# A change to a kernel

A Trainium2 kernel in raw Bass. Each change is traced through the code before it is run; then its result is given, and at the end why.

## The inputs

From the reference program:

~~~python
kernel_name = 'mk_prb_d2_jaxref_r8_5c1fb0'
~~~

The reference program's inputs, by name, type and shape:

~~~text
L0_attn_x: float32 [16, 256, 128]
L0_attn_q_w: float32 [128, 128]
L0_attn_q_b: float32 [128]
L0_attn_k_w: float32 [128, 128]
L0_attn_k_b: float32 [128]
L0_attn_v_w: float32 [128, 128]
L0_attn_v_b: float32 [128]
L0_attn_out_w: float32 [128, 128]
L0_attn_out_b: float32 [128]
L0_attn_proj: float32 [32, 8]
L0_attn_gamma: float32 [128]
L0_attn_beta: float32 [128]
L0_ffn_wqkv: float32 [2, 128, 1536]
L0_ffn_q_scale: float32 [2, 64]
L0_ffn_k_scale: float32 [2, 64]
L0_ffn_wo: float32 [2, 512, 128]
L0_ffn_ln_g: float32 [2, 128]
L0_ffn_ln_b: float32 [2, 128]
L0_ffn_w1: float32 [2, 128, 682]
L0_ffn_b1: float32 [2, 682]
L0_ffn_w2: float32 [2, 341, 128]
L0_ffn_b2: float32 [2, 128]
L1_attn_Wk: float32 [128, 128]
L1_attn_bk: float32 [128]
L1_attn_Wq: float32 [128, 128]
L1_attn_bq: float32 [128]
L1_attn_Wv: float32 [128, 128]
L1_attn_bv: float32 [128]
L1_attn_Wo: float32 [128, 128]
L1_attn_bo: float32 [128]
L1_ffn_Wr: float32 [128, 8]
L1_ffn_rb: float32 [8]
L1_ffn_W1: float32 [8, 128, 256]
L1_ffn_W2: float32 [8, 256, 128]
L1_ffn_W3: float32 [8, 128, 256]
L1_ffn_Ws1: float32 [128, 256]
L1_ffn_Ws2: float32 [256, 128]
L1_ffn_Ws3: float32 [128, 256]
~~~

## The kernel

This version passes the check below. Parts that the changes do not touch are left out, as marked.

~~~python
from contextlib import ExitStack
import numpy as np
import concourse.bass as bass
from concourse import mybir
ALU = mybir.AluOpType
ACT = mybir.ActivationFunctionType
AX = mybir.AxisListType
F32 = mybir.dt.float32
BF16 = mybir.dt.bfloat16
I32 = mybir.dt.int32
P = 128
BATCHES, SEQ, D = 16, 256, 128
G = 2
T = G * SEQ
TT = T // P
TURNS = BATCHES // G
FH, FD, FM = 16, 8, 32
LH, LD, WIN, DEPTH = 8, 64, 64, 2
INNER = LH * LD
# ... lines 20 to 22 left out
EX, EH = 8, 256
# ... lines 24 to 27 left out
COUNTS = {
    "xnT_ps": 1, "favor_qk_ps": 2, "favor_map_ps": 8, "favor_v_ps": 1, "favor_score_ps": 32,
    "favor_pv": 8, "favor_den": 2, "favor_out_ps": 1,
    "loc_raw_ps": 16, "loc_ss_ps": 4, "loc_sum_ps": 2, "loc_rT_ps": 2, "loc_rb_ps": 8, "loc_v_ps": 8,
    "loc_max_ps": 16, "loc_nmT_ps": 4, "loc_sT_ps": 32, "loc_den": 8, "loc_pv": 8, "loc_wo_ps": 4,
    "glu_mean_ps": 1, "glu_cen_ps": 1, "glu_var_ps": 2, "glu_rb_ps": 2, "glu_a_ps": 6, "glu_g_ps": 6, "glu_out_ps": 2,
    "xn2T_ps": 1, "att_qk_ps": 2, "att_v_ps": 1, "att_max_ps": 32, "att_nmT_ps": 1, "att_sT_ps": 32,
# ... lines 35 to 48 stand in the diff
    "vec_step": 1, "route_d": 1, "moe_base": 1,
    "loc_rot": 16, "favor_done": 1, "att_rest": 1, "att_part3": 1, "moe_xw": 8,
    "stack_in": 26 * 16, "nm_out": 16, "nm_in": 32,
}
def consts():
# ... lines 54 to 56 left out
    c["ident"] = np.eye(P, dtype=f)
# ... lines 58 to 65 left out
    c["winmask"] = np.concatenate([np.where(o, 0, NEG) for o in (ok0, ok1)] * G, 1).astype(b)
# ... lines 67 to 104 left out
def build(nc, w, x, out):
    with ExitStack() as ctx:
        def sb(name, shape, dt=F32):
            return ctx.enter_context(nc.sbuf_tensor(name, shape, dt))
        bank = [ctx.enter_context(nc.psum_tensor(f"bank{i}", [P, 512], F32)) for i in range(8)]
        sem = {n: ctx.enter_context(nc.semaphore(n)) for n in COUNTS}
# ... lines 111 to 117 left out
        W = {}
# ... lines 119 to 134 left out
        warm = sb("warm", [P, 1])
# ... lines 136 to 143 left out
        xnT = sb("xnT", [P, T])
        hT = sb("hT", [P, G, SEQ + 1])
# ... lines 146 to 165 left out
        xB = sb("xB", [P, T])
# ... lines 167 to 174 left out
        aqk, arest = fqs[:, 0:2, :], fqs[:, 2:4, :]
        parts = sb("parts", [P, 2, 3, T], BF16)
        more = parts[:].rearrange("p w s t -> p (w s t)").bitcast(F32)
# ... lines 178 to 188 left out
        xw = [cen[:], xB[:]]
# ... lines 190 to 197 left out
        sq4 = [lsq[:, 0, :], lsq[:, 1, :], silu[:, 0, :], silu[:, 1, :]]
        dnm = nc.dram_tensor("dnm", [2, AH, T], BF16, kind="Internal").ap()
# ... lines 200 to 212 stand in the diff
                   "route_T": "seven", "moe_g": "seven", "moe_w": "seven", "moe_u": "seven", "att_max": "seven",
                   "att_nmT": "seven", "favor_qk": "seven", "favor_v": "spare", "att_v": "acc", "att_sT": "five", "loc_pv": "norm", "loc_nmT": "rows", "favor_out": "norm"}
        turns_of = {n: 0 for n in RINGS}
        LONG = [("glu_var", 1), ("glu_rb", 1)]
        last_in, first_in, AT = {}, {}, {}
        def job(name, k, freed_by, count, ahead=0):
            ring = ("quad", "wide", "quad", "wide1")[k // 4] if name == "loc_max" else "long" if (name, k) in LONG else RING_OF[name] if name in RING_OF else "short"
            i = RINGS[ring][turns_of[ring] % len(RINGS[ring])]
            turns_of[ring] += 1
            AT[name, k] = (i, last_in[i] if i in last_in else None, ahead)
            last_in[i] = (freed_by, count, ahead, last_in[i] if i in last_in else None)
        def favor_jobs(*slot):
            if slot in FAVOR_AT:
                quad = FAVOR_AT[slot]
                if quad % 4 == 0:
                    job("favor_pv", quad // 4, "favor_att", quad // 4 + 1)
                for n in range(4 * quad, 4 * quad + 4):
# ... lines 230 to 236 left out
        for l in range(DEPTH):
            job("loc_ss", l, "loc_ss", l + 1)
            for c in range(8):
                job("loc_raw", 8 * l + c, "loc_sq", 8 * l + c + 1)
                if l == 0 and c % 4 == 1:
                    for i in range(c - 1, c + 3):
                        job("favor_map", i, "favor_phi", i + 1)
            favor_jobs(l, "raws")
            for j in range(0 if l else EARLY, TT - 1):
                job("loc_v", TT * l + j, "loc_v", TT * l + j + 1)
            job("loc_sum", l, "loc_sum", l + 1)
            job("loc_v", TT * l + TT - 1, "loc_v", TT * l + TT)
            favor_jobs(l, "sums")
# ... lines 250 to 254 left out
            for g in range(2):
                for i in range(4):
                    job("loc_max", 8 * l + 4 * g + i, "loc_mx", 8 * l + 4 * g + (i if g == 0 else (i + 1) % 4) + 1)
            job("loc_nmT", 2 * l, "loc_nmT", 2 * l + 1)
            for n in range(5):
                k = 4 * l + n
                if n == 2:
                    job("loc_nmT", 2 * l + 1, "loc_nmT", 2 * l + 2)
# ... lines 263 to 269 stand in the diff
                    job("loc_pv", k - 1, "loc_o", k)
            for b in range(G):
                job("loc_wo", 2 * l + b, "loc_x", 2 * l + b + 1)
            if l == 0:
                favor_jobs(l, "mean")
                job("glu_mean", l, "glu_cen", l + 1)
                job("glu_var", l, "glu_var", l + 1)
                favor_jobs(l, "var")
                job("glu_rb", l, "glu_hn", l + 1)
                favor_jobs(l, "gain")
                for c in range(3):
                    job("glu_g", 3 * l + c, "glu_gate", 3 * l + c + 1)
                    job("glu_a", 3 * l + c, "glu_hid", 3 * l + c + 1)
            else:
                job("glu_cen", 0, "glu_sq", 2)
                for c in range(3):
# ... lines 286 to 288 left out
                        job("glu_var", 1, "glu_var", 2)
# ... lines 290 to 303 stand in the diff
            for pair in MAX_AT[q][part] if q in MAX_AT else ():
# ... lines 305 to 324 left out
        job("favor_qk", 0, "favor_qk", 1, ahead=1)
# ... lines 326 to 333 left out
        def bank_of(name, k=0):
            return bank[AT[name, k][0]]
        def counters(eng, it):
            def now(name, count):
                return COUNTS[name] * (it + 1) + count
            def prior(name, count=None):
                return COUNTS[name] * it + (COUNTS[name] if count is None else count)
            def freed(name, k=0):
                i, before, ahead = AT[name, k]
                by, count, turn, held = before if before else last_in[i]
                if turn and before and it + 1 == TURNS and not ahead:
                    by, count, turn, held = held
                turn += it - ahead - (0 if before else 1)
                return sem[by], max(COUNTS[by] * (turn + 1) + count, 1)
            return now, prior, freed
        @block.sync
        def _(sp):
            for n in COUNTS:
                sp.sem_inc(sem[n], COUNTS[n])
# ... lines 353 to 357 left out
            for it in range(TURNS):
                now, prior, freed = counters(sp, it)
                if it + 1 < TURNS:
                    sp.wait_ge(sem["x_kept"], now("x_kept", 1))
# ... lines 362 to 368 left out
                for level, ready in enumerate(("att_part1", "att_part2", "att_part3")):
                    sp.wait_ge(sem[ready], now(ready, 1))
                    for w_, st_, g in PLACES[level]:
                        for odd in range(2):
                            r0 = 64 * odd + AD * g
                            sp.dma_start(st_[r0:r0 + AD, :, :],
                                         parts[64 * odd:64 * odd + 64, w_, level, :]).then_inc(sem["stack_in"], 16)
# ... lines 376 to 385 left out
            sp.wait_ge(stored, 16 * (TURNS + 1))
        N_LOADS = len(W)
        @block.gpsimd
        def _(pool):
            pool.wait_ge(loaded, 16 * N_LOADS)
            nc.gpsimd.memset(hT[:], 0.0).then_inc(started, 1)
# ... lines 392 to 400 left out
            for it in range(TURNS):
                now, prior, freed = counters(pool, it)
                def rotate(l):
                    for p, (qk, g) in enumerate(PAIRS):
                        m, c = 4 * l + p, 4 * qk + 2 * g
                        pool.wait_ge(sem["loc_c"], now("loc_c", 2 * m + 2))
                        nc.gpsimd.tensor_tensor(lc[:, c, :], lc[:, c, :], lsb[2 * (m % 2)],
                                                ALU.subtract).then_inc(sem["loc_rot"], 1)
# ... lines 409 to 413 left out
                pool.wait_ge(sem["result"], prior("result"))
# ... lines 415 to 428 stand in the diff
            pe.wait_ge(loaded, 16 * N_LOADS)
# ... lines 430 to 448 left out
            I = W["ident"]
# ... lines 450 to 453 left out
            def turn_input(it):
                now, prior, freed = counters(pe, it)
                pe.wait_ge(*freed("xnT"))
                pe.wait_ge(sem["xn"], now("xn", 1))
                transpose4(bank_of("xnT"), xn, "xnT_ps")
            def favor_query(it, i):
                now, prior, freed = counters(pe, it)
                pe.wait_ge(sem["xnT"], now("xnT", 1))
# ... lines 462 to 475 stand in the diff
                o = bank_of("favor_v")
                for j in range(TT):
                    last = mm(o[:, j * P:(j + 1) * P], xnT[:, j * P:(j + 1) * P], W["fw"][:, 2, :],
                              start=True, stop=True)
                last.then_inc(sem["favor_v_ps"], 1)
            def att_project(it, b):
# ... lines 482 to 487 left out
                                  W["aw"][:, 3 + side, :], start=False, stop=(side == 1), skip_group_check=True)
# ... lines 489 to 495 stand in the diff
            favor_values(0)
            for it in range(TURNS):
                now, prior, freed = counters(pe, it)
                def favor_map(w_):
                    pe.wait_ge(sem["favor_sq"], now("favor_sq", w_ + 1))
# ... lines 501 to 509 left out
                def favor_score(quad):
                    b, c = divmod(quad, 4)
                    t = b * SEQ
                    if quad == 0:
                        pe.wait_ge(sem["favor_phi"], now("favor_phi", 8))
                    for k in range(4):
                        pe.wait_ge(*freed("favor_score", 4 * quad + k))
# ... lines 517 to 524 left out
                def favor_pv(quad):
                    b, c = divmod(quad, 4)
                    if c == 0:
                        pe.wait_ge(*freed("favor_pv", b))
                        pe.wait_ge(sem["favor_v"], now("favor_v", 1))
                    o = bank_of("favor_pv", b)
                    pe.wait_ge(sem["favor_p"], now("favor_p", 4 * quad + 4))
                    side = c // 2 * SEQ
                    for kt, (p0, q0) in enumerate(((0, 0), (SEQ, P))):
                        for k in range(4):
                            last = mm(o[32 * k:32 * k + 32, side + q0:side + SEQ], avz[:, 2 * b + kt, 4 * c + k, :],
                                      fpt[(4 * quad + k) % 8][:, p0:p0 + SEQ - q0],
                                      start=(c == 0 and kt == 0), stop=(c == 3 and kt == 1), skip_group_check=True)
                    last.then_inc(sem["favor_pv"], 1)
                def favor_den(b):
                    pe.wait_ge(sem["favor_sums"], now("favor_sums", b + 1))
                    mm(bank_of("favor_pv", b)[:], W["den"][:], heads[:, b, :], start=True, stop=True).then_inc(
                        sem["favor_den"], 1)
                def favor_heads(*slot):
                    if slot in FAVOR_AT:
                        favor_score(FAVOR_AT[slot])
                    if slot in FAVOR_PV:
                        favor_pv(FAVOR_PV[slot])
                def favor_project():
# ... lines 549 to 551 left out
                    for j in range(TT):
                        b, t = divmod(j, 2)
# ... lines 554 to 556 left out
                                      start=(side == 0), stop=(side == 1))
# ... lines 558 to 565 stand in the diff
                        if g == 0:
                            pe.wait_ge(*freed("loc_ss", l))
# ... lines 568 to 574 left out
                    for p, (qk, g) in enumerate(PAIRS):
                        for ab in range(2):
                            n, c = 8 * l + 2 * p + ab, 4 * qk + 2 * g + ab
                            pe.wait_ge(*freed("loc_raw", n))
                            mm(bank_of("loc_raw", n)[:], W["wqkv"][:, l, c * P:(c + 1) * P], h,
# ... lines 580 to 584 left out
                        if p == 2:
                            sums(0)
                    def values(j):
                        pe.wait_ge(*freed("loc_v", TT * l + j))
                        b, t = divmod(j, 2)
                        mm(bank_of("loc_v", TT * l + j)[:], hT[:, b, t * P:(t + 1) * P],
                           W["wqkv"][:, l, 2 * INNER:3 * INNER], start=True, stop=True).then_inc(sem["loc_v_ps"], 1)
# ... lines 592 to 620 left out
                    for g in range(2):
                        k = 8 * l + 4 * g
                        for i in range(4):
                            pe.wait_ge(*freed("loc_max", k + i))
# ... lines 625 to 627 left out
                        for bt in range(TT):
                            b, t = divmod(bt, 2)
                            q0, c0 = b * SEQ + t * P, bt * P
                            for ab in range(2):
                                c = 2 * g + ab
                                for u in range(1 + t):
                                    k0, m = (b * SEQ + (u + 1) * WIN, WIN) if t else (q0, P)
                                    for i in range(4):
                                        r = slice(32 * i, 32 * i + 32)
                                        ins = mm(bank_of("loc_max", k + i)[u * WIN:u * WIN + m, c0:c0 + P],
# ... lines 638 to 641 left out
                        if g == 0:
                            favor_heads(l, "nmT")
# ... lines 644 to 651 left out
                        last.then_inc(sem["loc_nmT_ps"], 1)
                    maxima_rows(0)
# ... lines 654 to 660 stand in the diff
                        spans = ((0, 0, 192), (192, P, P))
                        for ab in range(2):
# ... lines 663 to 678 left out
                    def loc_pv(k):
                        g, b = divmod(k % 4, 2)
# ... lines 681 to 690 left out
                        pe.wait_ge(sem["loc_v"], now("loc_v", TT * (l + 1)))
# ... lines 692 to 699 left out
                    for n in range(5):
                        k = 4 * l + n
                        if n == 2:
                            maxima_rows(1)
                        if n < 4:
# ... lines 705 to 711 stand in the diff
                    for b in range(G):
                        n = 2 * l + b
                        pe.wait_ge(*freed("loc_wo", n))
                        pe.wait_ge(sem["loc_o"], now("loc_o", 4 * l + 3 + b))
# ... lines 716 to 719 left out
                    if l == 0:
# ... lines 721 to 727 stand in the diff
                        pe.wait_ge(sem["glu_sq"], now("glu_sq", l + 1))
                        for j in range(TT):
                            last = mm(o[:, j:j + 1], csq[:, j * P:(j + 1) * P], W["mean"][:, 0:1], start=True, stop=True)
                        last.then_inc(sem["glu_var_ps"], 1)
                        favor_heads(l, "var")
# ... lines 733 to 739 left out
                        favor_heads(l, "gain")
# ... lines 741 to 747 left out
                            mm(o[0:m, :], w1s[:, l, r0:r0 + m], cen[:], start=True, stop=True).then_inc(sem["glu_a_ps"], 1)
# ... lines 749 to 755 stand in the diff
                        for c, (r0, m) in enumerate(HC):
# ... lines 757 to 762 left out
                            if c == 0:
                                pe.wait_ge(*freed("glu_var", 1))
                                o = bank_of("glu_var", 1)
                                pe.wait_ge(sem["glu_sq"], now("glu_sq", 2))
                                for j in range(TT):
                                    last = mm(o[:, j:j + 1], csq[:, j * P:(j + 1) * P], W["mean"][:, 0:1],
# ... lines 769 to 784 left out
                    else:
                        for j in range(TT):
                            mm(o[:, j * P:(j + 1) * P], xB[:, j * P:(j + 1) * P], I[:], start=(j == 0), stop=False,
# ... lines 788 to 797 left out
                    if l == 0:
# ... lines 799 to 805 stand in the diff
                transpose4(o, ftm, "xn2T_ps")
# ... lines 807 to 817 left out
                pe.wait_ge(*freed("att_v"))
                o = bank_of("att_v")
                for j in range(TT):
# ... lines 821 to 826 stand in the diff
                        pe.wait_ge(*freed("moe_g", n))
# ... lines 828 to 923 left out
                def att_pv(quad):
                    b, i = divmod(quad, 4)
                    if i == 0:
                        pe.wait_ge(*freed("att_pv", b))
                        pe.wait_ge(sem["att_v"], now("att_v", 1))
                    o = bank_of("att_pv", b)
                    pe.wait_ge(sem["att_p"], now("att_p", 4 * quad + 4))
# ... lines 931 to 937 left out
                def att_den(b):
                    pe.wait_ge(sem["att_sums"], now("att_sums", b + 1))
                    mm(bank_of("att_pv", b)[:], W["den"][:], heads[:, b, :], start=True, stop=True).then_inc(
                        sem["att_den"], 1)
                for pair in range(G * AH // 2 + 2):
                    if pair < G * AH // 2:
# ... lines 944 to 950 left out
                if it + 1 < TURNS:
# ... lines 952 to 955 left out
        def _(act):
            A = nc.scalar.activation
            act.wait_ge(prep, 14)
            act.wait_ge(started, 9)
            def shifted(src, name, k):
                A(hT[0:64, :, 0:SEQ], src[0:64, :].rearrange("p (b t) -> p b t", b=G), ACT.Copy).then_inc(sem[name], 1)
                A(hT[64:P, :, 1:SEQ + 1], src[64:P, :].rearrange("p (b t) -> p b t", b=G), ACT.Copy).then_inc(sem[name], 1)
# ... lines 963 to 970 stand in the diff
                A(lv[:, j, :], bank_of("loc_v", j)[:], ACT.Copy).then_inc(sem["loc_v"], 1)
            def spread_values(name):
                z = avz[:].rearrange("p j (a s k) e -> p (j a) s k e", a=2, s=2)
                v = bank_of(name)[:].rearrange("p (x s k d) -> p x s k d", x=2 * TT, s=2, k=4)
                for s in range(2):
                    last = A(z[:, :, s, :, 16 * s:16 * s + AD], v[:, :, s], ACT.Copy)
                last.then_inc(sem[name], 1)
            def queries(it):
                now, prior, freed = counters(act, it)
                act.wait_ge(sem["att_part3"], prior("att_part3"))
                for i in range(2):
                    act.wait_ge(sem["favor_qk_ps"], now("favor_qk_ps", i + 1))
                    A(fqk[:, i, :], bank_of("favor_qk", i)[:], ACT.Identity, bias=fbias[:, i:i + 1],
                      scale=FD ** -0.5).then_inc(sem["favor_qk"], 1)
                for i in range(2):
                    act.wait_ge(sem["favor_qk"], now("favor_qk", i + 1))
                    A(fsq[:, i, :], fqk[:, i, :], ACT.Square).then_inc(sem["favor_sq"], 1)
            turn_input(0)
            for j in range(EARLY):
                early_value(0, j)
            queries(0)
            for it in range(TURNS):
                now, prior, freed = counters(act, it)
                for l in range(DEPTH):
                    for c in range(8):
# ... lines 996 to 999 left out
                        A(sq4[c % 4], bank_of("loc_raw", n)[:], ACT.Square).then_inc(sem["loc_sq"], 1)
                        if l == 0 and c % 4 == 1:
                            if c == 1:
                                act.wait_ge(sem["att_pv"], prior("att_pv"))
                            for i in range(c - 1, c + 3):
                                act.wait_ge(sem["favor_map_ps"], now("favor_map_ps", i + 1))
                                A(phi[:, i, :], bank_of("favor_map", i)[:], ACT.Exp, bias=phibias[:, 0:1]).then_inc(
                                    sem["favor_phi"], 1)
                    act.wait_ge(sem["loc_ss_ps"], now("loc_ss_ps", 2 * l + 2))
                    A(lsq[:, 0, :], bank_of("loc_ss", l)[:], ACT.Copy).then_inc(sem["loc_ss"], 1)
                    for j in range(0 if l else EARLY, TT):
                        n = TT * l + j
                        act.wait_ge(sem["loc_v_ps"], now("loc_v_ps", n + 1))
                        if l:
                            act.wait_ge(sem["loc_pv"], now("loc_pv", 4))
                        A(lv[:, j, :], bank_of("loc_v", n)[:], ACT.Copy).then_inc(sem["loc_v"], 1)
                    if l == 0:
                        act.wait_ge(sem["favor_v_ps"], now("favor_v_ps", 1))
                        act.wait_ge(sem["att_pv"], prior("att_pv"))
                        spread_values("favor_v")
                    act.wait_ge(sem["loc_rT_ps"], now("loc_rT_ps", l + 1))
                    A(lrT[:], bank_of("loc_rT", l)[0:48, 0:256].bitcast(BF16), ACT.Copy).then_inc(sem["loc_rT"], 1)
                    act.wait_ge(sem["favor_pv"], now("favor_pv", 4 * l + 4))
                    if l == 0:
                        act.wait_ge(sem["final_ps"], prior("final_ps"))
                    A(heads[:, l, :], bank_of("favor_pv", l)[:], ACT.Copy).then_inc(sem["favor_sums"], 1)
                    for k in range(16 * l, 16 * l + 16):
                        if k % 8 == 0:
                            g = k // 8 % 2
                            act.wait_ge(sem["loc_nmT_ps"], now("loc_nmT_ps", 2 * l + g + 1))
                            A(lnmT[:, g, :], bank_of("loc_nmT", 2 * l + g)[:, 0:256].bitcast(BF16), ACT.Copy).then_inc(
                                sem["loc_nmT"], 1)
                        act.wait_ge(sem["loc_sT_ps"], now("loc_sT_ps", k + 1))
# ... lines 1033 to 1042 stand in the diff
                        A(csq, cen[:], ACT.Square).then_inc(sem["glu_sq"], 1)
                        for c, (r0, m) in enumerate(HC):
# ... lines 1045 to 1048 left out
                            A(gate[0:m, n % 2, :], bank_of("glu_g", n)[0:m, :], ACT.Gelu,
                                    bias=b1s[0:m, 6 * l + 2 * c + 1:6 * l + 2 * c + 2]).then_inc(sem["glu_gate"], 1)
                    else:
                        act.wait_ge(sem["glu_cen_ps"], now("glu_cen_ps", 1))
                        A(csq, bank_of("glu_cen")[:], ACT.Square).then_inc(sem["glu_sq"], 1)
                        act.wait_ge(sem["glu_rb_ps"], now("glu_rb_ps", 2))
                        A(cen[:], bank_of("glu_rb", 1)[:], ACT.Copy).then_inc(sem["glu_gain"], 1)
                        for c, (r0, m) in enumerate(HC):
# ... lines 1057 to 1075 stand in the diff
                    act.wait_ge(sem["att_qk_ps"], now("att_qk_ps", i + 1))
                    A(aqk[:, i, :], bank_of("att_qk", i)[:], ACT.Identity, bias=apb[:, i:i + 1],
                      scale=(AD ** -0.5, 1.0)[i]).then_inc(sem["att_qk"], 1)
                act.wait_ge(sem["route_d"], now("route_d", 1))
                A(rsm[:, 4:6, :], rsm[:, 2:4, :], ACT.Exp).then_inc(sem["route_exp"], 1)
# ... lines 1081 to 1091 stand in the diff
                        if n >= 2:
                            act.wait_ge(sem["moe_h"], now("moe_h", n - 1))
                        A(silu[:, n % 2, :], bank_of("moe_g", n)[:], ACT.Silu).then_inc(sem["moe_silu"], 1)
                def widen(q):
                    act.wait_ge(sem["moe_w_ps"], now("moe_w_ps", q))
                    if q >= 3:
                        act.wait_ge(sem["moe_xw"], now("moe_xw", q - 2))
                    A(wide_w[q % 2], bank_of("moe_w", q)[:], ACT.Copy).then_inc(sem["moe_w"], 1)
# ... lines 1100 to 1106 stand in the diff
                    gates(q)
                    if q == EX:
# ... lines 1109 to 1114 stand in the diff
                    act.wait_ge(sem["att_sT_ps"], now("att_sT_ps", k + 1))
                    if k >= 8:
                        act.wait_ge(sem["att_pv"], now("att_pv", k // 4 - 1))
                    A(apr[k % 8], bank_of("att_sT", k)[:], ACT.Exp).then_inc(sem["att_p"], 1)
                    if k == 21:
                        act.wait_ge(sem["att_pv"], now("att_pv", 4))
                        act.wait_ge(sem["favor_out_ps"], now("favor_out_ps", 1))
                        A(heads[:, 0, :], bank_of("att_pv", 0)[:], ACT.Copy).then_inc(sem["att_sums"], 1)
                act.wait_ge(sem["att_pv"], now("att_pv", 8))
                A(heads[:, 1, :], bank_of("att_pv", 1)[:], ACT.Copy).then_inc(sem["att_sums"], 1)
        @block.vector
        def _(dve):
# ... lines 1127 to 1153 left out
            V.tensor_tensor(W["rows"][:, 3, :], W["rows"][:, 3, :], W["rows"][:, 6, :], ALU.add)
            for i, r in enumerate((1, 5)):
                V.tensor_tensor(W["rows"][:, r, :], bank[3][:, i * D:(i + 1) * D], W["rows"][:, r, :], ALU.add)
# ... lines 1157 to 1162 left out
            def link(ins):
                step[0] += 1
                ins.then_inc(sem["vec_step"], 1)
                dve.wait_ge(sem["vec_step"], COUNTS["vec_step"] + step[0])
# ... lines 1167 to 1180 left out
                V.tensor_copy(rt[:, 0:1], W["ident"][:, 0:1])
# ... lines 1182 to 1189 left out
            def norm(src, dst, eps):
# ... lines 1191 to 1196 left out
            def input_moments(it):
                dve.wait_ge(x_in_sem, it * 16 + 16)
                for j in range(TT):
                    ins = V.bn_stats(st_in[:, j, :], x_in[:, j, :])
                link(ins)
                V.tensor_copy(rt[:, 0:1], W["ident"][:, 0:1])
                for j in range(TT):
                    ins = V.bn_aggr(mv_in[:, j, :], st_in[:, j, :])
                link(ins)
                link(V.tensor_scalar(ra[:, TT:2 * TT], mv_in[:, :, 1], 1e-5, None, ALU.add))
# ... lines 1207 to 1225 left out
            for it in range(TURNS):
# ... lines 1227 to 1232 left out
                def favor_heads(*slot):
                    if slot in FAVOR_AT:
                        quad = FAVOR_AT[slot]
                        if quad >= 2:
                            dve.wait_ge(sem["favor_pv"], now("favor_pv", quad - 1))
# ... lines 1238 to 1241 left out
                for l in range(DEPTH):
# ... lines 1243 to 1274 left out
                    V.tensor_tensor(lr3[:, :, 2, :], rest, lr3[:, :, 1, :], ALU.subtract).then_inc(sem["loc_rs"], 1)
# ... lines 1276 to 1284 left out
                    for g in range(2):
# ... lines 1286 to 1288 left out
                            V.tensor_reduce(lmx[:, :, i, g], bank_of("loc_max", 8 * l + h)[:].rearrange("p (j k) -> p j k", j=TT),
                                            AX.X, ALU.max).then_inc(sem["loc_mx"], 1)
# ... lines 1291 to 1294 left out
                        V.scalar_tensor_tensor(lo, mx, -1.0, hi, ALU.mult, ALU.subtract).then_inc(sem["loc_nm"], 1)
                    favor_out(l)
                    for n in range(4):
                        k = 4 * l + n
                        g, b = divmod(n, 2)
                        dve.wait_ge(sem["loc_den"], now("loc_den", k + 1))
                        V.reciprocal(lrec[:, k % 2, :], bank_of("loc_den", k)[:, 0:SEQ]).then_inc(sem["loc_rec"], 1)
                        dve.wait_ge(sem["loc_rec"], now("loc_rec", k + 1))
                        dve.wait_ge(sem["loc_pv"], now("loc_pv", k + 1))
                        V.tensor_tensor(loT[:, 2 * g:2 * g + 2, b * SEQ:(b + 1) * SEQ],
                                        bank_of("loc_pv", k)[:].rearrange("p (a t) -> p a t", a=2),
                                        lrec[:, k % 2, :].unsqueeze(1).broadcast_to([P, 2, SEQ]),
                                        ALU.mult).then_inc(sem["loc_o"], 1)
                        if k == 5:
# ... lines 1309 to 1314 left out
                            if it + 1 < TURNS:
                                input_scale(it + 1)
                    for b in range(G):
                        n, t = 2 * l + b, slice(b * SEQ, (b + 1) * SEQ)
# ... lines 1319 to 1327 stand in the diff
                    favor_heads(l, "mean")
                    if l:
                        moments(res)
                        link(V.tensor_scalar(ra[:, TT:2 * TT], mv[:, :, 1], 1e-6, None, ALU.add))
                        for j in range(TT):
# ... lines 1333 to 1340 stand in the diff
                    rsqrt(2 * TT if l or it + 1 < TURNS else TT).then_inc(sem["glu_rs"], 1)
                    if l == 0 and it + 1 < TURNS:
                        dve.wait_ge(sem["glu_rs"], now("glu_rs", 1))
                        input_root()
                    favor_heads(l, "var")
                    if l:
                        dve.wait_ge(sem["glu_rs"], now("glu_rs", 2))
                        dve.wait_ge(sem["x_kept"], now("x_kept", 1))
# ... lines 1349 to 1352 left out
                    if l == 0:
                        dve.wait_ge(sem["glu_rb_ps"], now("glu_rb_ps", l + 1))
                        V.tensor_tensor(cen[:], cen[:], bank_of("glu_rb", l)[:], ALU.mult).then_inc(sem["glu_hn"], 1)
                        favor_heads(l, "gain")
                        for c, (r0, m) in enumerate(HC):
                            n = 3 * l + c
                            dve.wait_ge(sem["glu_a_ps"], now("glu_a_ps", n + 1))
                            dve.wait_ge(sem["glu_gate"], now("glu_gate", n + 1))
# ... lines 1361 to 1363 left out
                    else:
                        dve.wait_ge(sem["glu_gain"], now("glu_gain", 1))
# ... lines 1366 to 1375 left out
                        def hidden(c):
                            m = HC[c][1]
                            dve.wait_ge(sem["glu_as"], now("glu_as", c + 1))
                            dve.wait_ge(sem["glu_gate"], now("glu_gate", 4 + c))
# ... lines 1380 to 1390 left out
                    dve.wait_ge(sem["glu_out_ps"], now("glu_out_ps", l + 1))
# ... lines 1392 to 1397 stand in the diff
                wide = lambda a: a.unsqueeze(2).broadcast_to([P, TT, EX])
# ... lines 1399 to 1404 left out
                for hot in (one, two):
                    link(V.tensor_reduce(rsm[:, 0, :], choice, AX.X, ALU.max))
                    link(V.tensor_tensor(tmp, choice, wide(rsm[:, 0, :]), ALU.is_equal))
                    link(V.tensor_tensor(tmp, tmp, rank, ALU.mult))
                    link(V.tensor_reduce(rsm[:, 1, :], tmp, AX.X, ALU.max))
                    link(V.tensor_tensor(hot, rank, wide(rsm[:, 1, :]), ALU.is_equal))
# ... lines 1411 to 1416 left out
                V.tensor_tensor(rsm[:, 2, :], rsm[:, 6, :], rsm[:, 0, :], ALU.subtract)
                V.tensor_tensor(rsm[:, 3, :], rsm[:, 7, :], rsm[:, 0, :], ALU.subtract).then_inc(sem["route_d"], 1)
# ... lines 1419 to 1431 left out
                V.tensor_tensor(wf3[:, :, 2, :], rest, wf3[:, :, 1, :], ALU.subtract).then_inc(sem["route_w"], 1)
                dve.wait_ge(sem["att_part1"], now("att_part1", 1))
                V.tensor_tensor(arest, aqk, parts[:, :, 0, :], ALU.subtract).then_inc(sem["att_rest"], 1)
# ... lines 1435 to 1452 left out
                                            AX.X, ALU.max).then_inc(sem["att_mx"], 1)
# ... lines 1454 to 1458 left out
                dve.wait_ge(sem["att_mx"], now("att_mx", 32))
                link(V.tensor_scalar(anm[:, :, 0, :], amx[:], -1.0, None, ALU.mult))
                V.scalar_tensor_tensor(anm[:, :, 1, :], amx[:], -1.0, anm[:, :, 0, :], ALU.mult,
                                       ALU.subtract).then_inc(sem["att_nm"], 1)
# ... lines 1463 to 1474 left out
def kernel(**inputs):
# ... lines 1476 to 1509 left out
    wqkv = g("L0_ffn_wqkv").transpose(1, 0, 2)
# ... lines 1511 to 1546 left out
~~~

## The check

Each version is built for the chip and then run in the instruction-level simulator with its race detector on. The run must end, and the outputs must be finite and agree with the reference within bounds. A version can fail by a data race, a semaphore race, a deadlock, NaN or inf, wrong values, a read of memory that it has not written, or a refusal by the build. The simulator fills memory that was never written with NaN and refuses most reads of bytes that still belong to an earlier tile.

## Change 1, to the kernel above

~~~diff
--- before.py
+++ after.py
@@ -35,14 +35,14 @@
     "att_pv": 8, "att_den": 2, "route_ps": 1, "moe_g_ps": 18, "moe_u_ps": 18, "moe_out_ps": 9,
     "route_T_ps": 1, "moe_w_ps": 8,
     "final_ps": 1,
-    "x_kept": 1, "xnT": 1, "hT": 4, "favor_qk": 2, "favor_sq": 2, "favor_phi": 8, "favor_sums": 2, "att_sums": 2,
+    "x_kept": 1, "xnT": 1, "hT": 3, "favor_qk": 2, "favor_sq": 2, "favor_phi": 8, "favor_sums": 2, "att_sums": 2,
     "loc_sq": 16, "loc_ss": 2, "loc_rT": 2, "loc_v": 8, "loc_nmT": 4, "loc_p": 32,
-    "glu_h": 8, "glu_sq": 2, "glu_gain": 1, "glu_gate": 6,
+    "glu_h": 4, "glu_sq": 2, "glu_gain": 1, "glu_gate": 6,
     "xn2T": 1, "att_qk": 2, "att_part1": 1, "att_part2": 1, "att_nmT": 1, "att_p": 32, "route_exp": 1, "moe_silu": 18,
     "route_T": 1, "moe_w": 8,
     "xn": 1, "favor_v": 1, "favor_p": 32, "favor_att": 2, "favor_res": 1,
     "loc_c": 16, "loc_sum": 2, "loc_rs": 2, "loc_qk": 16, "loc_mx": 16, "loc_nm": 4,
-    "loc_rec": 8, "loc_o": 8, "loc_x": 4,
+    "loc_rec": 8, "loc_o": 8, "loc_x": 4, "loc_lo": 4, "glu_lo": 1,
     "glu_cen": 1, "glu_var": 2, "glu_rs": 2, "glu_hn": 1, "glu_gs": 3, "glu_as": 3, "glu_hid": 6, "glu_x": 1,
     "x1": 1, "xn2": 1, "att_v": 1, "att_rec": 2, "att_mx": 32, "att_nm": 1, "att_o": 2, "route_l": 1, "route_w": 1,
     "moe_h": 18, "result": 1,
@@ -200,13 +200,13 @@
         block = ctx.enter_context(nc.Block())
         EARLY = 2
         FAVOR_AT = {(0, "raws"): 0, (0, "sums"): 1, (0, "rb", 0): 2, (0, "rb", 2): 3,
-                    (0, "mean"): 4, (0, "var"): 5, (0, "gain"): 6, (1, "sums"): 7}
+                    (0, "mean"): 4, (0, "var"): 5, (0, "gain"): 6, (1, "raws"): 7}
         FAVOR_PV = {(0, "sums"): 0, (0, "rb", 0): 1, (0, "rb", 2): 2, (0, "nmT"): 3,
-                    (0, "var"): 4, (0, "gain"): 5, (0, "out"): 6, (1, "nmT"): 7}
+                    (0, "var"): 4, (0, "gain"): 5, (0, "out"): 6, (1, "sums"): 7}
         ORDER = [EX] + list(range(EX))
         MAX_AT = {3: ((), (0,), (1, 2)), 4: ((3,), (4,), (5,)), 5: ((6,), (7,), (8,)),
                   6: ((9,), (10,), (11,)), 7: ((12,), (13,), (14, 15))}
-        RINGS = {"short": range(0, 6), "long": range(6, 8), "quad": range(0, 4), "norm": range(4, 8), "rows": [4, 7, 5, 6], "wide": [4, 5, 6, 0], "wide1": [4, 5, 7, 0],
+        RINGS = {"short": range(0, 6), "long": range(6, 8), "quad": range(0, 4), "norm": range(4, 8), "rows": [3, 7, 3, 6], "wide": [4, 5, 6, 0], "wide1": [4, 5, 7, 0],
                  "five": range(0, 5), "seven": [0, 1, 2, 3, 4, 7, 5], "acc": [6], "tail": [7, 5], "spare": [7]}
         RING_OF = {"favor_pv": "long", "att_pv": "tail", "loc_ss": "long",
                    "loc_sT": "quad", "loc_wo": "quad", "loc_den": "norm", "final": "acc",
@@ -263,7 +263,7 @@
                 if n < 4:
                     for i in range(4):
                         job("loc_sT", 4 * k + i, "loc_p", 4 * k + i + 1)
-                if l == 1 and n == 3:
+                if l == 1 and n == 2:
                     job("favor_out", 0, "favor_res", 1)
                 if n >= 1:
                     job("loc_den", k - 1, "loc_rec", k)
@@ -290,14 +290,14 @@
                     if c == 1:
                         job("glu_rb", 1, "glu_gain", 1)
             job("glu_out", l, "x1" if l else "glu_x", 1)
-        job("xnT", 0, "hT", 2, ahead=1)
-        for j in range(EARLY):
-            job("loc_v", j, "loc_v", j + 1, ahead=1)
+        job("xnT", 0, "xnT", 1, ahead=1)
+        job("loc_v", 0, "loc_v", 1, ahead=1)
         job("xn2T", 0, "xn2T", 1)
         job("route", 0, "route_l", 1)
         for i in range(2):
             job("att_qk", i, "att_qk", i + 1)
         job("att_v", 0, "att_v", 1)
+        job("loc_v", 1, "loc_v", 2, ahead=1)
         def weight_job(q):
             job("moe_w", q, "moe_w", q)
         def max_jobs(q, part):
@@ -415,14 +415,15 @@
                 nc.gpsimd.tensor_tensor(x1[:], x_in[:], W["rows"][:, 3, :].unsqueeze(1).broadcast_to([P, TT, D]),
                                         ALU.add).then_inc(sem["x_kept"], 1)
                 rotate(1)
-                pool.wait_ge(sem["att_part2"], now("att_part2", 1))
-                nc.gpsimd.tensor_tensor(parts[:, :, 2, :], arest, parts[:, :, 1, :],
-                                        ALU.subtract).then_inc(sem["att_part3"], 1)
                 for q in range(1, EX + 1):
                     pool.wait_ge(sem["moe_w"], now("moe_w", q))
                     if q >= 3:
                         pool.wait_ge(sem["moe_u_ps"], now("moe_u_ps", 2 * q - 2))
                     nc.gpsimd.tensor_tensor(xw[q % 2], xn2T[:], wide_w[q % 2], ALU.mult).then_inc(sem["moe_xw"], 1)
+                    if q == 1:
+                        pool.wait_ge(sem["att_part2"], now("att_part2", 1))
+                        nc.gpsimd.tensor_tensor(parts[:, :, 2, :], arest, parts[:, :, 1, :],
+                                                ALU.subtract).then_inc(sem["att_part3"], 1)
         @block.tensor
         def _(pe):
             mm = nc.tensor.matmul
@@ -462,14 +463,13 @@
                 pe.wait_ge(*freed("favor_qk", i))
                 o = bank_of("favor_qk", i)
                 mm(o[:], W["fw"][:, i, :], xnT[:], start=True, stop=True).then_inc(sem["favor_qk_ps"], 1)
-            def early_values(it):
+            def early_value(it, j):
                 now, prior, freed = counters(pe, it)
                 pe.wait_ge(sem["hT"], now("hT", 2))
-                for j in range(EARLY):
-                    pe.wait_ge(*freed("loc_v", j))
-                    b, t = divmod(j, 2)
-                    mm(bank_of("loc_v", j)[:], hT[:, b, t * P:(t + 1) * P],
-                       W["wqkv"][:, 0, 2 * INNER:3 * INNER], start=True, stop=True).then_inc(sem["loc_v_ps"], 1)
+                pe.wait_ge(*freed("loc_v", j))
+                b, t = divmod(j, 2)
+                mm(bank_of("loc_v", j)[:], hT[:, b, t * P:(t + 1) * P],
+                   W["wqkv"][:, 0, 2 * INNER:3 * INNER], start=True, stop=True).then_inc(sem["loc_v_ps"], 1)
             def favor_values(it):
                 now, prior, freed = counters(pe, it)
                 pe.wait_ge(*freed("favor_v"))
@@ -489,7 +489,8 @@
                 if b == G - 1:
                     last.then_inc(sem["final_ps"], 1)
             turn_input(0)
-            early_values(0)
+            for j in range(EARLY):
+                early_value(0, j)
             for i in range(2):
                 favor_query(0, i)
             pe.wait_ge(sem["favor_qk"], COUNTS["favor_qk"] + 2)
@@ -558,8 +559,11 @@
                     last.then_inc(sem["favor_out_ps"], 1)
                 for l in range(DEPTH):
                     h = hT[:, :, 0:SEQ]
-                    pe.wait_ge(sem["hT"], now("hT", 2 * (l + 1)))
+                    pe.wait_ge(sem["hT"], now("hT", 2 + l))
+                    if l:
+                        pe.wait_ge(sem["glu_lo"], now("glu_lo", 1))
                     if it == 0 and l == 0:
+                        pe.wait_ge(sem["xnT"], now("xnT", 1))
                         pe.wait_ge(sem["favor_qk"], now("favor_qk", 2))
                         pe.wait_ge(sem["loc_v"], now("loc_v", EARLY))
                     def sums(g):
@@ -654,7 +658,7 @@
                     def loc_sT(k):
                         g, b = divmod(k % 4, 2)
                         t = b * SEQ
-                        for i in range(4):
+                        for i in (1, 2, 0, 3):
                             pe.wait_ge(*freed("loc_sT", 4 * k + i))
                             mm(bank_of("loc_sT", 4 * k + i)[:, 0:LSPAN], W["ident4"][:, 0:P], W["bandmask"][:],
                                start=True, stop=False, skip_group_check=True)
@@ -705,7 +709,7 @@
                             loc_sT(k)
                         if n == 0:
                             favor_den(l)
-                        if l == 1 and n == 3:
+                        if l == 1 and n == 2:
                             favor_project()
                         if n >= 1:
                             loc_pv(k - 1)
@@ -721,7 +725,8 @@
                         favor_heads(l, "mean")
                         pe.wait_ge(*freed("glu_mean", l))
                         o = bank_of("glu_mean", l)
-                        pe.wait_ge(sem["glu_h"], now("glu_h", 4))
+                        pe.wait_ge(sem["glu_h"], now("glu_h", 2))
+                        pe.wait_ge(sem["loc_lo"], now("loc_lo", 2))
                         mm(o[:], W["mean"][:], h, start=True, stop=True).then_inc(sem["glu_mean_ps"], 1)
                         pe.wait_ge(*freed("glu_var", l))
                         o = bank_of("glu_var", l)
@@ -749,7 +754,8 @@
                     else:
                         pe.wait_ge(*freed("glu_cen"))
                         for b in range(G):
-                            pe.wait_ge(sem["glu_h"], now("glu_h", 6 + 2 * b))
+                            pe.wait_ge(sem["glu_h"], now("glu_h", 3 + b))
+                            pe.wait_ge(sem["loc_lo"], now("loc_lo", 3 + b))
                             last = mm(bank_of("glu_cen")[:, b * SEQ:(b + 1) * SEQ], W["center"][:], hT[:, b, 0:SEQ],
                                       start=True, stop=True)
                         last.then_inc(sem["glu_cen_ps"], 1)
@@ -799,7 +805,7 @@
                         favor_heads(l, "out")
                 if it + 1 < TURNS:
                     turn_input(it + 1)
-                    early_values(it + 1)
+                    early_value(it + 1, 0)
                 pe.wait_ge(*freed("xn2T"))
                 o = bank_of("xn2T")
                 pe.wait_ge(sem["xn2"], now("xn2", 1))
@@ -821,6 +827,8 @@
                     last = mm(o[:, j * P:(j + 1) * P], xn2T[:, j * P:(j + 1) * P], W["aw"][:, 2, :],
                               start=True, stop=True)
                 last.then_inc(sem["att_v_ps"], 1)
+                if it + 1 < TURNS:
+                    early_value(it + 1, 1)
                 def expert_gate(q):
                     for i in range(2):
                         n = 2 * q + i
@@ -963,8 +971,8 @@
             def turn_input(it):
                 now, prior, freed = counters(act, it)
                 act.wait_ge(sem["xnT_ps"], now("xnT_ps", 1))
+                shifted(bank_of("xnT"), "hT", 0)
                 A(xnT[:], bank_of("xnT")[:], ACT.Copy).then_inc(sem["xnT"], 1)
-                shifted(bank_of("xnT"), "hT", 0)
             def early_value(it, j):
                 now, prior, freed = counters(act, it)
                 act.wait_ge(sem["loc_v_ps"], now("loc_v_ps", j + 1))
@@ -1033,10 +1041,10 @@
                         if k >= 8:
                             act.wait_ge(sem["loc_pv"], now("loc_pv", k // 4 - 1))
                         A(lp[k % 8], bank_of("loc_sT", k)[:, 0:LSPAN], ACT.Exp).then_inc(sem["loc_p"], 1)
+                    A(warm[:], W["ident"][:, 0:1], ACT.Gelu)
                     for b in range(G):
                         t = slice(b * SEQ, (b + 1) * SEQ)
                         act.wait_ge(sem["loc_x"], now("loc_x", 2 * l + b + 1))
-                        A(hT[0:64, b, 0:SEQ], xB[0:64, t], ACT.Copy).then_inc(sem["glu_h"], 1)
                         A(hT[64:P, b, 1:SEQ + 1], xB[64:P, t], ACT.Copy).then_inc(sem["glu_h"], 1)
                     if l == 0:
                         act.wait_ge(sem["glu_cen"], now("glu_cen", l + 1))
@@ -1057,19 +1065,17 @@
                             act.wait_ge(sem["glu_gs"], now("glu_gs", c + 1))
                             A(glu_gates[c][0:m, :], glu_gates[c][0:m, :], ACT.Gelu,
                               bias=b1s[0:m, 7 + 2 * c:8 + 2 * c]).then_inc(sem["glu_gate"], 1)
-                    if l:
-                        A(warm[:], W["ident"][:, 0:1], ACT.Exp)
+                    A(warm[:], W["ident"][:, 0:1], ACT.Exp)
                     if l == 0:
                         act.wait_ge(sem["glu_x"], now("glu_x", 1))
-                        shifted(xB, "hT", 2)
+                        A(hT[64:P, :, 1:SEQ + 1], xB[64:P, :].rearrange("p (b t) -> p b t", b=G), ACT.Copy).then_inc(
+                            sem["hT"], 1)
                 if it + 1 < TURNS:
                     turn_input(it + 1)
                 if it + 1 < TURNS:
                     early_value(it + 1, 0)
                 act.wait_ge(sem["xn2"], now("xn2", 1))
                 A(x1[:].rearrange("p t d -> p (t d)"), bank_of("glu_out", 1)[:], ACT.Copy).then_inc(sem["x1"], 1)
-                if it + 1 < TURNS:
-                    early_value(it + 1, 1)
                 act.wait_ge(sem["xn2T_ps"], now("xn2T_ps", 1))
                 A(xn2T[:], bank_of("xn2T")[:], ACT.Copy).then_inc(sem["xn2T"], 1)
                 for i in range(2):
@@ -1081,11 +1087,7 @@
                 act.wait_ge(sem["att_qk"], now("att_qk", 2))
                 act.wait_ge(sem["stack_in"], prior("stack_in"))
                 A(parts[:, :, 0, :], aqk, ACT.Copy).then_inc(sem["att_part1"], 1)
-                act.wait_ge(sem["att_rest"], now("att_rest", 1))
-                A(parts[:, :, 1, :], arest, ACT.Copy).then_inc(sem["att_part2"], 1)
-                act.wait_ge(sem["att_v_ps"], now("att_v_ps", 1))
-                act.wait_ge(sem["favor_pv"], now("favor_pv", 8))
-                spread_values("att_v")
+                A(warm[:], W["ident"][:, 0:1], ACT.Silu)
                 def gates(q):
                     for n in (2 * q, 2 * q + 1):
                         act.wait_ge(sem["moe_g_ps"], now("moe_g_ps", n + 1))
@@ -1100,7 +1102,14 @@
                 gates(0)
                 act.wait_ge(sem["route_T_ps"], now("route_T_ps", 1))
                 A(wT, bank_of("route_T")[0:3 * EX, 0:256].bitcast(BF16), ACT.Copy).then_inc(sem["route_T"], 1)
+                act.wait_ge(sem["att_v_ps"], now("att_v_ps", 1))
+                act.wait_ge(sem["favor_pv"], now("favor_pv", 8))
+                spread_values("att_v")
                 widen(1)
+                act.wait_ge(sem["att_rest"], now("att_rest", 1))
+                A(parts[:, :, 1, :], arest, ACT.Copy).then_inc(sem["att_part2"], 1)
+                if it + 1 < TURNS:
+                    early_value(it + 1, 1)
                 gates(1)
                 for q in range(2, EX + 1):
                     widen(q)
@@ -1109,6 +1118,7 @@
                         act.wait_ge(sem["att_nmT_ps"], now("att_nmT_ps", 1))
                         act.wait_ge(sem["nm_out"], prior("nm_out"))
                         A(anmT[:], bank_of("att_nmT")[0:2 * AH, 0:256].bitcast(BF16), ACT.Copy).then_inc(sem["att_nmT"], 1)
+                A(warm[:], W["ident"][:, 0:1], ACT.Exp)
                 if it + 1 < TURNS:
                     queries(it + 1)
                 for k in range(G * AH):
@@ -1319,9 +1329,14 @@
                         dve.wait_ge(sem["loc_wo_ps"], now("loc_wo_ps", n + 1))
                         V.tensor_tensor(xB[:, t], bank_of("loc_wo", n)[:, 0:SEQ], (xB if l else xnT)[:, t],
                                         ALU.add).then_inc(sem["loc_x"], 1)
+                        dve.wait_ge(sem["loc_x"], now("loc_x", n + 1))
+                        V.tensor_copy(hT[0:64, b, 0:SEQ], xB[0:64, t]).then_inc(sem["loc_lo"], 1)
+                    if l == 0 and it + 1 < TURNS:
+                        input_moments(it + 1)
                     if l == 0:
                         dve.wait_ge(sem["glu_mean_ps"], now("glu_mean_ps", l + 1))
-                        dve.wait_ge(sem["glu_h"], now("glu_h", 4))
+                        dve.wait_ge(sem["glu_h"], now("glu_h", 2))
+                        dve.wait_ge(sem["loc_lo"], now("loc_lo", 2))
                         V.tensor_tensor(cen[:].rearrange("p (b t) -> p b t", b=G), hT[:, :, 0:SEQ],
                                               bank_of("glu_mean", l)[:].rearrange("p (b t) -> p b t", b=G),
                                               ALU.subtract).then_inc(sem["glu_cen"], 1)
@@ -1333,8 +1348,6 @@
                             ins = V.scalar_tensor_tensor(res[:, j, :], res[:, j, :], mv[:, j, 0:1], W["rows"][:, 2, :],
                                                          ALU.subtract, ALU.mult)
                         link(ins)
-                    elif it + 1 < TURNS:
-                        input_moments(it + 1)
                     dve.wait_ge(sem["glu_var_ps"], now("glu_var_ps", l + 1))
                     V.tensor_scalar(ra[:, 0:TT], bank_of("glu_var", l)[:, 0:TT], 1e-5, None, ALU.add).then_inc(sem["glu_var"], 1)
                     dve.wait_ge(sem["glu_var"], now("glu_var", l + 1))
@@ -1392,6 +1405,9 @@
                     if l == 0:
                         V.scalar_tensor_tensor(xB[:], bank_of("glu_out", 0)[:], W["cols"][:, 12:13], xB[:],
                                                ALU.add, ALU.add).then_inc(sem["glu_x"], 1)
+                        dve.wait_ge(sem["glu_x"], now("glu_x", 1))
+                        V.tensor_copy(hT[0:64, :, 0:SEQ], xB[0:64, :].rearrange("p (b t) -> p b t", b=G)).then_inc(
+                            sem["glu_lo"], 1)
                 norm(bank_of("glu_out", 1)[:].rearrange("p (t d) -> p t d", t=TT), ftm, 1e-5).then_inc(sem["xn2"], 1)
                 dve.wait_ge(sem["route_ps"], now("route_ps", 1))
                 R = [route[:, i, :].rearrange("p (t e) -> p t e", t=TT) for i in range(10)]
~~~

### Trace

1. The hunks in order.
- COUNTS: hT 4→3, glu_h 8→4, new loc_lo 4 and glu_lo 1.
- FAVOR_AT and FAVOR_PV: quad 7 moves to (1,"raws") and (1,"sums"). Ring "rows" becomes [3,7,3,6].
- Job favor_out moves from n==3 to n==2.
- Job xnT is freed by ("xnT",1) instead of ("hT",2). Job loc_v 1 (ahead=1) moves behind att_v.
- Pool: the att_part3 subtract moves behind xw of q=1.
- PE: early_values becomes early_value(it,j), and its prologue calls become a loop. New waits on glu_lo, loc_lo and xnT appear, with a new mask order (1,2,0,3) in loc_sT. favor_project moves to n==2, early value 0 stays after turn_input, and early value 1 goes after att_v.
- ACT: shifted comes before the xnT copy, lower-half hT copies are removed, and warm activations are added. spread_values, parts 1 and early_value 1 are delayed.
- DVE: two new hT[0:64] copies, and input_moments moves earlier.

2. Do the hT counts match? Per turn ACT adds 2 in `shifted(bank_of("xnT"), "hT", 0)` and 1 in the upper-half copy after glu_x, which makes 3. PE waits `now("hT", 2 + l)`, that is 2 then 3. glu_h gets 1 per b, so 2 per layer and 4 per turn. The waits are 2 for l=0 and 3+b for l=1. loc_lo is also one per (l,b), with waits 2 and 3+b. glu_lo is one per turn. All totals agree.

3. Are the new DVE writes to hT[0:64] ordered? `V.tensor_copy(hT[0:64, b, 0:SEQ], xB[0:64, t])` follows a wait on loc_x n+1, which covers the same-engine read of xB. It also follows loc_wo_ps, which PE issues after its projections and values from hT; matmuls complete in program order. The glu_x copy follows glu_out_ps, later than the mean matmul, and DVE's own read of hT for cen is earlier with glu_hn and glu_hid between. The next turn's shifted waits for xnT_ps, which PE issues after waiting loc_lo 3+b and reading hT for glu_cen. The order is carried by those semaphores. An SBUF to SBUF copy on partitions 0–63 is legal for DVE.

4. Does loc_sT's order (1,2,0,3) break ACT's `now("loc_sT_ps", k + 1)`? The reordered loop issues the mask matmuls with stop=False. The increments sit in later lines that are left out and unchanged, so nothing printed shows a mismatch.

5. input_moments(it+1) now precedes the glu_mean wait. Its data needs x_kept from Pool, which depends on rotate(0) and the previous result, both earlier than this point on DVE. ra[:, TT:2*TT] is still written before rsqrt reads it. No cycle shows here.

6. Which bank does early value 1 get now? RING_OF is printed whole, and xnT, loc_v, xn2T, route and att_qk are not in it, so all use "short", `range(0, 6)`. The short jobs run: xnT at turn count n, loc_v 0 at n+1, xn2T n+2, route n+3, att_qk 0 n+4, att_qk 1 n+5. att_v is in "acc" [6] and takes no short turn. loc_v 1 is therefore n+6, which modulo 6 is xnT's bank; call it B. The intervening jobs do not touch B, so last_in[B] is still xnT's tuple.
Before the change loc_v 1 was n+2 and had its own bank; att_qk 1 was the job that followed xnT in B.

7. Is loc_v 1 itself waited rightly? Its before is ("xnT",1,1,...). Turn becomes 1 + it − 1 = it, so the prologue waits xnT ≥ 1·(0+1)+1 = 2. ACT's turn_input(0) supplies that ahead of early_value(0,1). This closes.

8. What does the next occupant of B wait for? After loc_v 1, last_in[B] = ("loc_v", 2, 1, xnT tuple). The ring "seven" = [0,1,2,3,4,7,5] holds all of banks 0–5, and route_T, moe_g, moe_w and moe_u use it, so one of the first seven of these jobs takes B with ahead=0. The favor_qk jobs with ahead=1 are made only after those first seven jobs.
In freed, for turns before the last: by="loc_v", count=2, turn = 1 + it, meaning the copy of early value 1 for the next turn. ACT does that after gates(0), the route_T copy, widen(1) and att_part2, so whether this already closes a cycle depends on which early job has B. The order of those jobs is in left-out lines.

9. And on the last turn, it = 7 with TURNS = 16/2 = 8? The line `if turn and before and it + 1 == TURNS and not ahead:` replaces the entry once: `by, count, turn, held = held`. That gives by="xnT", count=1, turn=1, because xnT too is an ahead job. It is an if, not a loop, so xnT's own held entry is never reached. Then turn += 7 − 0 − 0, giving 8, and the wait is COUNTS["xnT"]·(8+1)+1 = 10.

10. Can xnT reach 10? SP starts it at 1. ACT increments it once per turn_input: once for turn 0 and once for each `if it + 1 < TURNS`, that is 7 more. The final value is 1 + 8 = 9. No turn_input(8) exists, on PE or on ACT. So PE waits for ever at that expert job in the last turn, for instance at `pe.wait_ge(*freed("moe_g", n))` if a moe_g has B.
In the old code each ahead job on a short bank lay over an ordinary one: xnT, loc_v 0 and loc_v 1 had three adjacent banks, so one unwinding sufficed.

11. Could another job with ahead=0 come between loc_v 1 and xnT in B? The job list from xnT to loc_v 1 is complete in the diff, and only att_v on bank 6 is off the short ring. So the two ahead entries are stacked.

12. Remaining places. Pool's att_part3 behind q=1 needs ACT's att_part2, which comes after widen(1) and att_rest; DVE gives att_rest after route_w, so no cycle shows there. favor_out at n==2 matches PE's favor_project at n==2. The warm activations write only the private [P,1] tile from ident. Quad 7's earlier slots exist in favor_jobs as "raws" and "sums"; PE's calls for them are left out.

13. Weighing: the hT rework closes by loc_lo and glu_lo. The bank table does not close: xnT and loc_v 1 share a bank while freed steps back only one ahead entry, so the last turn asks xnT for 10 when it ends at 9. A possible earlier cycle in step 8 would also be a hang. The forecast is that PE stops and the other engines wait with it.

Verdict before the run: it deadlocks (chance of passing: 6 in 100).

### Result

The version failed with a data race.

~~~text
PsumBankConflict: PSUM bank conflict (core 0): Activation READ(bank2) and the earlier PE WRITE(bank2) both use PSUM bank 2, partitions 0-31, and nothing orders them: the earlier instruction is PE instruction #26 and engine Activation is only synchronized with PE instructions through #24.
Prior Instruction I-991 :  PE Matmult wait:S[att_mx]>=32 out=[dt.float32@bank2_set:[[512, 128], [1, 512]]] in=[dt.float32@xnT_set:[[512, 128], [1, 512]], dt.float32@w_fw_set+128:[[640, 128], [1, 128]]] start_tensor_calc=True stop_tensor_calc=True tile_size=(128, 128) tile_position=(0, 0)  update:S[favor_qk_ps]++1
Current Instruction I-14605 : ACT Activation wait:S[loc_v_ps]>=10 out=[dt.float32@lv_set+512:[[2048, 128], [1, 512]]] in=[dt.float32@bank2_set:[[512, 128], [1, 512]], 0, 1, 0] func=ActivationFunctionType.Copy  update:S[loc_v]++1
~~~

## Trying a fix

In the prologue, ACT's `early_value(0, 1)` (`loc_v_ps` >= 8+2 = 10, `lv` column 1) reads bank 2 while PE #26, `favor_query(0, 1)`, writes it. PE's `att_mx` >= 32 is the starting count: `freed` for this ahead job at turn 0 looks back before the run. Moving `job("loc_v", 1, ...)` behind `att_v` put it six short turns after `xnT`, in bank 2. Adjacent again, `xnT` and both values get banks 2, 3, 4, which also ends step 9's double unwinding. ACT's late copy is a related slip: PE's third "seven" job takes bank 2, yet ACT needs four (`moe_g` 0 and 1, `route_T`, `moe_w` 1) before that copy. Bank 4 is fifth, safe only if those four lead; copying before `gates(0)` needs no such guess.

~~~diff
--- before.py
+++ after.py
@@ -292,5 +292,6 @@
             job("glu_out", l, "x1" if l else "glu_x", 1)
         job("xnT", 0, "xnT", 1, ahead=1)
-        job("loc_v", 0, "loc_v", 1, ahead=1)
+        for j in range(EARLY):
+            job("loc_v", j, "loc_v", j + 1, ahead=1)
         job("xn2T", 0, "xn2T", 1)
         job("route", 0, "route_l", 1)
@@ -298,5 +299,4 @@
             job("att_qk", i, "att_qk", i + 1)
         job("att_v", 0, "att_v", 1)
-        job("loc_v", 1, "loc_v", 2, ahead=1)
         def weight_job(q):
             job("moe_w", q, "moe_w", q)
@@ -1088,4 +1088,6 @@
                 act.wait_ge(sem["stack_in"], prior("stack_in"))
                 A(parts[:, :, 0, :], aqk, ACT.Copy).then_inc(sem["att_part1"], 1)
+                if it + 1 < TURNS:
+                    early_value(it + 1, 1)
                 A(warm[:], W["ident"][:, 0:1], ACT.Silu)
                 def gates(q):
@@ -1109,6 +1111,4 @@
                 act.wait_ge(sem["att_rest"], now("att_rest", 1))
                 A(parts[:, :, 1, :], arest, ACT.Copy).then_inc(sem["att_part2"], 1)
-                if it + 1 < TURNS:
-                    early_value(it + 1, 1)
                 gates(1)
                 for q in range(2, EX + 1):
~~~

Of the jobs, bank 2 then holds only `xnT` before the first `favor_qk` 1, and PE waits for the `xnT` copy there. Each ahead job lies over an ordinary one, so one unwinding serves the last turn. PE still issues early value 1 after `att_v`, which needs no expert result, so ACT can copy it before `gates(0)`. Semaphore totals stay. The risk is a second fault elsewhere in the large change, such as the moved quad 7 or ring "rows", whose calls are partly left out. Chance of passing: 77 in 100.

The patched version passed the check.

The pass confirms that the bank clash is gone, in the simulator; the patched version was not run on a chip. No run tested the table lines without the earlier ACT copy, so whether that copy was needed stays unproven; the claim of a second hang takes PE's expert jobs in an order that is left out. The patch gives up `loc_v` 1's later place in the table and part of its delay on ACT. `if turn and before` still unwinds one entry only.

## Why change 1 failed

The rule that decides the case is in the Trainium skill's page "PSUM — Partial Sum Buffer": two engines on one bank and quadrant must be ordered by a semaphore, since the hardware does not arbitrate. On trn2 an overlap raises `PSUM_COLLISION` and mostly spoils the read, so a run on a chip can go wrong too. Here both instructions use the whole of the same bank, so PE can also overwrite the value before ACT reads it.

Before the change the banks protected the prologue: there `loc_v` 1 had a bank to itself, and of the jobs `favor_qk` 1 shared one only with `xnT`, whose copies into `hT` and `xnT` PE waits for (in `early_values` and `favor_query`).

The trace in hindsight. Step 7 ran only loc_v 1's own wait in the prologue, and closed. No step visited `for i in range(2): favor_query(0, i)`, printed just below the changed loop. Step 8 passed over favor_qk because its jobs come after those first seven jobs; in the prologue no expert job runs. Numbering B and the bank of `favor_qk` 1 would have shown the shared bank, but that count needs job lines that are left out; the number 2 comes from the message.

The last-turn hang of steps 9 and 10 is sound arithmetic (10 wanted, 9 reached), not run. Step 13 made it the forecast, and that forecast and the verdict of a deadlock are false: the run ended on the race in the prologue, which comes earlier. Step 8 also stopped short of the likely hang in turn 0, which no run reached.

To carry over. When a change moves a job in a table that deals out PSUM banks, number the banks and run the prologue too, because waits that look one turn back are already met there and the jobs that separate two users in the steady loop have not run.
